# A change to a kernel

A Trainium2 kernel in Tile for eight cores. Each change is traced through the code before it is run; then its result is given, and at the end why.

## The inputs

From the reference program:

~~~python
kernel_name = 'mk_decoder_preln_d1_seqx_r4_8a57bb'
~~~

The reference program's inputs, by name, type and shape, before any split over the cores:

~~~text
x: bfloat16 [8, 100, 512]
ctx_2048: bfloat16 [8, 361, 512]
L0_attn_w_qkv: bfloat16 [1536, 512]
L0_attn_b_qkv: bfloat16 [1536]
L0_attn_w_out: bfloat16 [512, 512]
L0_attn_b_out: bfloat16 [512]
L0_xattn_Wq: bfloat16 [512, 512]
L0_xattn_bq: bfloat16 [512]
L0_xattn_Wk: bfloat16 [512, 512]
L0_xattn_bk: bfloat16 [512]
L0_xattn_Wv: bfloat16 [512, 512]
L0_xattn_bv: bfloat16 [512]
L0_xattn_Wo: bfloat16 [512, 512]
L0_xattn_bo: bfloat16 [512]
L0_ffn_gate_w: bfloat16 [8, 512]
L0_ffn_gate_b: bfloat16 [8]
L0_ffn_W1: bfloat16 [8, 256, 512]
L0_ffn_W2: bfloat16 [8, 512, 256]
L0_ffn_W3: bfloat16 [8, 256, 512]
L0_ffn_Ws1: bfloat16 [256, 512]
L0_ffn_Ws2: bfloat16 [512, 256]
L0_ffn_Ws3: bfloat16 [256, 512]
~~~

## The kernel

This version passes the check below.

~~~python
import math
import concourse.bass as bass
import concourse.tile as tile
from concourse import mybir
from concourse.kernels.custom_comms.operand import DstId, remote_transfer
from concourse.libnrt import (
    TRN2_NUM_CORES_PER_NODE,
    PhysicalAddress,
    get_dma_mask_from_physical,
    logical_to_physical_core_id,
)
BF = mybir.dt.bfloat16
F32 = mybir.dt.float32
ALU = mybir.AluOpType
ACT = mybir.ActivationFunctionType
AX = mybir.AxisListType
ET = mybir.EngineType
T = 100
C = 361
CP = 363
D = 512
E = 8
NEG = -1.0e30
EPS = 1e-5
LIMIT = 1.0e17
SC = 1.0 / math.sqrt(32.0)
KC = [(0, 121), (121, 120), (241, 120)]
BAT = ("core_a", "core_b", "hbm")
def input_shard_spec():
    return {"x": (BAT, None, None), "ctx_2048": (BAT, None, None)}
def gather_to_rank0(tc, everyA, everyB, mine):
    n = TRN2_NUM_CORES_PER_NODE
    def phys(lg, node4):
        return logical_to_physical_core_id(lg, node4, trn_type="TRN2")
    alike = all(phys(lg, 0) == phys(lg, 1) for lg in range(n))
    with tc.collective(replica_groups=[list(range(8))], shared_outs=[everyA[:], everyB[:]], sems=2) as cc:
        for arm in tc.SwitchCoreId([ET.Pool], n=n if alike else 4 * n):
            lg = arm.logical % n
            rank = lg % 8
            ids = [phys(lg - rank + r, arm.node_id_4) for r in range(8)]
            masks = [get_dma_mask_from_physical(p, ids[0]) for p in ids]
            pa = PhysicalAddress.from_phys(ids[0])
            cc.remote_dma_fused(
                [
                    remote_transfer(
                        dst_ids=[DstId(rid=pa.rid, pnc=pa.pnc)],
                        dma_engine_mask=masks[rank],
                        remote_sem=cc.sems[rank // 4].sem,
                        src=mine[:],
                        dst=(everyA, everyB)[rank // 4][:, rank % 4, :],
                    )
                ]
            )
            if rank == 0:
                for h, dst in enumerate((everyA, everyB)):
                    n_eng = sum(bin(m).count("1") for m in masks[4 * h : 4 * h + 4])
                    cc.wait_inc(cc.sems[h], n_eng, acquire=[dst[:]])
def kernel(tc, ins, outs):
    nc = tc.nc
    out = outs[0]
    ins = {k: (v[:] if len(v.shape) == 1 else v[:, :] if len(v.shape) == 2 else v[:, :, :]) for k, v in ins.items()}
    with (
        tc.sbuf_pool(name="w", bufs=1) as wp,
        tc.sbuf_pool(name="sb", bufs=1) as sb,
        tc.sbuf_pool(name="rot", bufs=2) as rot,
        tc.psum_pool(name="ps", bufs=1) as ps,
    ):
        ops = []
        def at(t, fn):
            ops.append((t, len(ops), fn))
        cnt = [0]
        def bk(shape, dt=F32):
            return pst("b", shape, dt, 6)
        def pst(tag, shape, dt=F32, bufs=1):
            cnt[0] += 1
            return ps.tile(shape, dt, name=f"{tag}{cnt[0]}", tag=tag, bufs=bufs)
        def mm(o, l, r, st, sp=False):
            nc.tensor.matmul(o, lhsT=l, rhs=r, start=st, stop=sp, skip_group_check=True)
        def rg(t, g):
            return t[32 * g : 32 * g + 32]
        def wtile(name, rows, cols):
            return wp.tile([128, cols // 128, rows], BF, name=name)
        P = {}
        with tc.manual_schedule(engines={ET.PE, ET.Activation, ET.DVE, ET.Pool, ET.SP}):
            x = sb.tile([T, D], BF, name="x")
            nc.sync.dma_start(out=x[:], in_=ins["x"][0])
            def wT(name, src, rows, cols, eng=nc.sync):
                t = wtile(name, rows, cols)
                eng.dma_start_transpose(out=t[:], in_=src)
                return t
            wk = wT("wk", ins["L0_attn_w_qkv"][512:1024, :], 512, 512)
            nc.scalar.preload_act_table_set("natural_log_exp_and_others")
            wq = wT("wq", ins["L0_attn_w_qkv"][0:512, :], 512, 512)
            ctx = sb.tile([121, 3, D], BF, name="ctx")
            wv = wT("wv", ins["L0_attn_w_qkv"][1024:1536, :], 512, 512)
            wo = wT("wo", ins["L0_attn_w_out"], 512, 512)
            xk = wT("xk", ins["L0_xattn_Wk"], 512, 512)
            xq = wT("xq", ins["L0_xattn_Wq"], 512, 512)
            xv = wT("xv", ins["L0_xattn_Wv"], 512, 512)
            xo = wT("xo", ins["L0_xattn_Wo"], 512, 512)
            ws1 = wT("ws1", ins["L0_ffn_Ws1"], 256, 512)
            ws3 = wT("ws3", ins["L0_ffn_Ws3"], 256, 512)
            ws2 = wT("ws2", ins["L0_ffn_Ws2"], 512, 256)
            w1, w3, w2, w2n = {}, {}, {}, {}
            order = [nc.alloc_registers(f"order{k}", engines=[ET.SP]) for k in range(E)]
            nsp = nc.alloc_registers("n_sp", engines=[ET.SP])
            def slot_load(k):
                e = bass.ds(P["order", k], 1)
                if k >= 3:
                    w2n[k] = wp.tile([128, 4, 256], BF, name=f"w2n_{k}")
                    nc.sync.dma_start(out=w2n[k][:], in_=ins["L0_ffn_W2"][e].rearrange("a (c p) i -> p (a c) i", p=128))
                w1[k] = wT(f"w1_{k}", ins["L0_ffn_W1"][e].rearrange("a i d -> (a i) d"), 256, 512)
                w3[k] = wT(f"w3_{k}", ins["L0_ffn_W3"][e].rearrange("a i d -> (a i) d"), 256, 512)
                if k < 3:
                    w2[k] = wT(f"w2_{k}", ins["L0_ffn_W2"][e].rearrange("a d i -> (a d) i"), 512, 256)
            ident = sb.tile([128, 128], BF, name="ident")
            nc.gpsimd.memset(ident[:], 1.0)
            nc.gpsimd.affine_select(
                out=ident[:], in_=ident[:], compare_op=ALU.is_equal, fill=0.0, base=0,
                pattern=[[-1, 128]], channel_multiplier=1,
            )
            ones = sb.tile([128, 128], BF, name="ones")
            nc.vector.memset(ones[:], 1.0)
            zeros = sb.tile([128, D], BF, name="zeros")
            nc.vector.memset(zeros[:], 0.0)
            B1 = sb.tile([128, D], BF, name="B1")
            nc.vector.memset(B1[:], 0.0)
            B = sb.tile([128, D], BF, name="B")
            nc.vector.memset(B[:], 0.0)
            gb = sb.tile([128, E], BF, name="gb")
            nc.gpsimd.dma_start(out=gb[:], in_=ins["L0_ffn_gate_b"].partition_broadcast(128))
            iop = sb.tile([128, 1], mybir.dt.int32, name="iop")
            nc.gpsimd.iota(iop[:], pattern=[[0, 1]], base=0, channel_multiplier=1)
            nc.gpsimd.dma_start(out=B1[0:3, :], in_=ins["L0_attn_b_qkv"].rearrange("(a n) -> a n", a=3))
            nc.gpsimd.dma_start(out=B1[3:4, :], in_=ins["L0_attn_b_out"].rearrange("(a n) -> a n", a=1))
            mkq = sb.tile([T, T], BF, name="mkq")
            nc.gpsimd.memset(mkq[:], 0.0)
            nc.gpsimd.affine_select(
                out=mkq[:], in_=mkq[:], compare_op=ALU.is_ge, fill=NEG, base=0,
                pattern=[[1, T]], channel_multiplier=-1,
            )
            ctxT = sb.tile([128, 4, CP], BF, name="ctxT")
            hot32 = sb.tile([128, T], BF, name="hot32")
            mine = sb.tile([128, D], BF, name="mine")
            everyA = sb.tile([128, 4, D], BF, name="everyA")
            everyB = sb.tile([128, 4, D], BF, name="everyB")
            gw = sb.tile([8, D], BF, name="gw")
            def ctxload(j):
                o, n = KC[j]
                nc.gpsimd.dma_start(out=ctx[0:n, j, :], in_=ins["ctx_2048"][0, o : o + n, :])
            def bload(row, nm):
                nc.gpsimd.dma_start(out=B[row : row + 1, :], in_=ins[nm].rearrange("(a n) -> a n", a=1))
            bload(5, "L0_xattn_bo")
            nc.gpsimd.memset(hot32[:], 0.0)
            nc.gpsimd.memset(hot32[32:33, :], 1.0)
            ctxload(0)
            bload(32, "L0_xattn_bq")
            nc.gpsimd.memset(mine[:], 0.0)
            ctxload(1)
            nc.gpsimd.memset(ctxT[:, :, 241:242], 0.0)
            nc.gpsimd.memset(ctxT[:, :, 362:363], 0.0)
            ctxload(2)
            nc.gpsimd.dma_start(out=gw[:], in_=ins["L0_ffn_gate_w"])
            bvB = sb.tile([121, D], BF, name="bvB")
            bm4 = sb.tile([128, 4], F32, name="bm4")
            nc.vector.tensor_reduce(
                out=bm4[:], in_=ident[:].rearrange("p (g c) -> p g c", g=4), axis=AX.X, op=ALU.add
            )
            bm = sb.tile([128, 4, T], BF, name="bm")
            nc.vector.tensor_copy(out=bm[:], in_=bm4[:].unsqueeze(2).to_broadcast([128, 4, T]))
            sel8 = sb.tile([128, 8, 128], BF, name="sel8")
            nc.vector.tensor_copy(out=sel8[:], in_=ident[:, 0:8].unsqueeze(2).to_broadcast([128, 8, 128]))
            gtop = sb.tile([128, E], F32, name="gtop")
            gidx = sb.tile([128, E], mybir.dt.uint32, name="gidx")
            gidf = sb.tile([128, E], F32, name="gidf")
            iopf = sb.tile([128, 1], F32, name="iopf")
            gcan = sb.tile([128, E], F32, name="gcan")
            gnf = sb.tile([128, 1], F32, name="gnf")
            gn = sb.tile([128, 1], mybir.dt.int32, name="gn")
            selE = sb.tile([128, E], BF, name="selE")
            def experts_order():
                nc.vector.max(out=gtop[:], in_=gb[:])
                nc.vector.tensor_scalar(
                    out=gcan[:], in0=gtop[:], scalar1=1.01, scalar2=gtop[:, 1:2], op0=ALU.add, op1=ALU.is_ge
                )
                nc.vector.tensor_reduce(out=gnf[:], in_=gcan[:], axis=AX.X, op=ALU.add)
                nc.vector.tensor_copy(out=gn[:], in_=gnf[:])
                nc.vector.max_index(out=gidx[:], in_max=gtop[:], in_values=gb[:])
            at(5.5, experts_order)
            def slot_sel():
                nc.gpsimd.tensor_copy(out=gidf[:], in_=gidx[:])
                nc.gpsimd.tensor_copy(out=iopf[:], in_=iop[:])
                nc.gpsimd.tensor_scalar(out=selE[:], in0=gidf[:], scalar1=iopf[:], scalar2=None, op0=ALU.is_equal)
            at(5.65, slot_sel)
            at(11.1, lambda: (nc.gpsimd.memset(everyA[:], 0.0), nc.gpsimd.memset(everyB[:], 0.0)))
            at(11.2, lambda: nc.gpsimd.dma_start(out=bvB[:], in_=ins["L0_xattn_bv"].partition_broadcast(121)))
            nreg = nc.alloc_registers("n", engines=[ET.PE, ET.Activation, ET.DVE, ET.Pool, ET.SP])
            by_eng = {r.engine: r for r in nreg}
            def n_load(eng):
                nc.reg_load(by_eng[eng], gn[0:1, 0:1])
            at(5.6, lambda: n_load(ET.Activation))
            at(21.99, lambda: n_load(ET.PE))
            at(15.35, lambda: n_load(ET.DVE))
            at(15.2, lambda: n_load(ET.Pool))
            def sp_regs():
                nc.reg_load([next(iter(r)) for r in order], gidx[0:1, 0:8])
                n_load(ET.SP)
                for k in range(E):
                    P["order", k] = nc.snap(order[k], engines=[ET.SP], donate=True, min_val=0, max_val=E - 1)
                slot_load(0)
                slot_load(1)
            at(10.0, sp_regs)
            st = sb.tile([T, 6], F32, name="st")
            mv = sb.tile([T, 2], F32, name="mv")
            l1 = sb.tile([T, 1], F32, name="l1")
            rs1 = sb.tile([T, 1], F32, name="rs1")
            xn = sb.tile([T, D], BF, name="xn")
            xT = sb.tile([128, 4, T], BF, name="xT")
            def f():
                nc.vector.bn_stats(out=st[:], in_=x[:])
                nc.vector.bn_aggr(out=mv[:], in_=st[:])
                nc.scalar.activation(l1[:], mv[:, 1:2], ACT.Ln, bias=EPS)
                nc.scalar.activation(rs1[:], l1[:], ACT.Exp, scale=-0.5)
                nc.vector.tensor_scalar(
                    out=xn[:], in0=x[:], scalar1=mv[:, 0:1], scalar2=rs1[:], op0=ALU.subtract, op1=ALU.mult
                )
                for hf in range(2):
                    pt = bk([128, 2, T], BF)
                    for k in range(2):
                        kk = 2 * hf + k
                        nc.tensor.transpose(pt[:, k, :], xn[:, 128 * kk : 128 * kk + 128], ident[0:T, 0:T])
                    if hf:
                        nc.scalar.copy(xT[:, 2:4], pt[:])
                    else:
                        nc.vector.tensor_copy(out=xT[:, 0:2], in_=pt[:])
            at(2.2, f)
            def warm(n, w=400):
                if "warm" not in P:
                    P["warm"] = pst("y", [128, D])
                for _ in range(n):
                    mm(P["warm"][:, 0:w], zeros[:, 0:128], zeros[:, 0:w], True, True)
            def warmb(n, w=400):
                p = bk([128, D])
                for _ in range(n):
                    mm(p[:, 0:w], zeros[:, 0:128], zeros[:, 0:w], True, True)
            at(21.85, lambda: warmb(2))
            at(21.95, lambda: warmb(1, 100))
            at(22.03, lambda: warmb(7))
            at(0.5, lambda: warm(7))
            at(2.15, lambda: warm(1))
            qz = sb.tile([128, 4, 4, T], BF, name="qz")
            kT = sb.tile([128, 4, T], BF, name="kT")
            pT = sb.tile([T, 4, 4, T], BF, name="pT")
            v = sb.tile([T, D], BF, name="v")
            def kproj():
                pk = bk([128, 4, T])
                for c in range(4):
                    for k in range(4):
                        mm(pk[:, c, :], wk[:, k, 128 * c : 128 * c + 128], xT[:, k, :], k == 0, k == 3)
                nc.scalar.copy(kT[:], pk[:])
            def qproj(c):
                pq = bk([128, T])
                for k in range(4):
                    mm(pq[:], wq[:, k, 128 * c : 128 * c + 128], xT[:, k, :], k == 0)
                mm(pq[:], B1[:, 128 * c : 128 * c + 128], sel8[:, 0, 0:T], False, True)
                masked(qz[:, c], pq, c == 1)
            def masked(dst, p, on_act):
                if on_act:
                    for g in range(4):
                        nc.scalar.activation(dst[:, g, :], p[:], ACT.Copy, scale=bm4[:, g : g + 1])
                else:
                    nc.vector.tensor_tensor(
                        out=dst, in0=p[:].unsqueeze(1).to_broadcast([128, 4, T]), in1=bm[:], op=ALU.mult
                    )
            def sview(c):
                return P["s", c][:]
            def smask(c):
                P["s", c] = bk([T, 4, T])
                mm(sview(c), ident[0:T, 0:T], mkq[:].unsqueeze(1).to_broadcast([T, 4, T]), True)
            def sself(c):
                mm(sview(c), kT[:, c, :], qz[:, c], False, True)
                nc.scalar.activation(pT[:, c], sview(c), ACT.Exp, scale=SC)
            def vproj(hf):
                cs = slice(256 * hf, 256 * hf + 256)
                p = bk([T, 256])
                for i in range(4):
                    mm(p[:], xT[:, i, :], wv[:, i, cs], i == 0)
                mm(p[:], sel8[:, 2, 0:T], B1[:, cs], False, True)
                if hf:
                    nc.vector.tensor_copy(out=v[:, cs], in_=p[:])
                else:
                    nc.scalar.copy(v[:, cs], p[:])
            at(2.0, lambda: smask(0))
            at(2.1, lambda: smask(1))
            at(4.8, kproj)
            at(5.70, lambda: qproj(0))
            at(5.80, lambda: qproj(1))
            at(5.90, lambda: qproj(2))
            at(6.00, lambda: sself(0))
            at(6.10, lambda: qproj(3))
            at(6.15, lambda: smask(2))
            at(6.20, lambda: sself(1))
            at(6.25, lambda: smask(3))
            at(6.40, lambda: sself(2))
            at(6.50, lambda: sself(3))
            at(6.60, lambda: vproj(0))
            at(6.70, lambda: vproj(1))
            def f():
                XT = P["XT"] = pst("xt", [128, 4, T])
                for o in range(4):
                    mm(XT[:, o, :], x[:, 128 * o : 128 * o + 128], ident[0:T, 0:T], o == 0)
            at(4.85, f)
            at(4.86, lambda: [mm(P["XT"][:, o, :], B1[:, 128 * o : 128 * o + 128], sel8[:, 3, 0:T], False) for o in range(4)])
            aT = sb.tile([128, 4, T], BF, name="aT")
            gx = sb.tile([128, 2, 5], F32, name="gx")
            def guard(i):
                nc.vector.tensor_reduce(
                    out=gx[:, 1, i : i + 1], in_=P["rg", i][:].rearrange("p a t -> p (a t)"), axis=AX.X, op=ALU.min
                )
            def recip(p, on_act, i):
                S = P["S", p]
                w = 1 if i > 2 else 2
                r = P["r", p] = P["rg", i] = rot.tile([128, w, T], F32, name=f"r{i}", bufs=1)
                if on_act:
                    lr = rot.tile([128, w, T], F32, name=f"lr{w}")
                    nc.scalar.activation(lr[:], S[:], ACT.Ln)
                    nc.scalar.activation(r[:], lr[:], ACT.Exp, scale=-1.0, accum_out=gx[:, 0, i : i + 1])
                else:
                    nc.vector.reciprocal(r[:], S[:])
            def nmul(p, dst):
                cs = slice(2 * p, 2 * p + 2) if dst is aT or p == 0 else slice(p + 1, p + 2)
                nc.vector.tensor_tensor(
                    out=dst[:, cs, :], in0=P["U", p][:], in1=P["r", p][:], op=ALU.mult
                )
            def sum1(c):
                if c % 2 == 0:
                    P["S", c // 2] = bk([128, 2, T])
                for g in range(4):
                    mm(rg(P["S", c // 2], g)[:, c % 2, :], ones[0:T, 0:32], pT[:, c, g, :], True, True)
            def pv1(c):
                if c % 2 == 0:
                    P["U", c // 2] = bk([128, 2, T])
                for g in range(4):
                    h = 4 * c + g
                    mm(rg(P["U", c // 2], g)[:, c % 2, :], v[:, 32 * h : 32 * h + 32], pT[:, c, g, :], True, True)
            def out1(c):
                for o in range(4):
                    mm(P["XT"][:, o, :], wo[:, c, 128 * o : 128 * o + 128], aT[:, c, :], False, c == 3)
            at(6.65, lambda: (sum1(0), sum1(1)))
            at(6.66, lambda: recip(0, True, 0))
            at(6.76, lambda: (sum1(2), sum1(3)))
            at(6.77, lambda: recip(1, True, 1))
            for c in range(4):
                at(10.0 + 0.1 * c, lambda c=c: pv1(c))
                if c % 2:
                    at(10.01 + 0.1 * c, lambda c=c: nmul(c // 2, aT))
                at(10.7 + 0.1 * c, lambda c=c: out1(c))
            k2 = sb.tile([128, 4, CP], BF, name="k2")
            v2 = sb.tile([121, 3, D], BF, name="v2")
            def ctxtr(j):
                o, n = KC[j]
                p = bk([128, 4, 122], BF)
                for k in range(4):
                    nc.tensor.transpose(p[:, k, 0:n], ctx[0:n, j, 128 * k : 128 * k + 128], ident[0:n, 0:n])
                if j < 3:
                    nc.vector.tensor_copy(out=ctxT[:, :, 121 * j : 121 * j + n], in_=p[:, :, 0:n])
                else:
                    nc.scalar.copy(ctxT[:, :, 121 * j : 121 * j + n], p[:, :, 0:n])
            for j in range(3):
                at((5.95, 6.605, 6.761)[j], lambda j=j: ctxtr(j))
            def k2proj(c, ks=range(4)):
                if 0 in ks:
                    P["k2", c] = bk([128, CP])
                p = P["k2", c]
                for k in ks:
                    mm(p[:], xk[:, k, 128 * c : 128 * c + 128], ctxT[:, k, :], k == 0, k == 3)
                if 3 in ks:
                    if c < 3:
                        nc.scalar.copy(k2[:, c, :], p[:])
                    else:
                        nc.vector.tensor_copy(out=k2[:, c, :], in_=p[:])
            at(11.4, lambda: k2proj(0, (0, 1)))
            at(11.65, lambda: k2proj(0, (3,)))
            at(11.7, lambda: normalized(0, x1T))
            at(11.8, lambda: k2proj(1))
            at(11.85, lambda: k2proj(2))
            at(11.86, lambda: k2proj(3, (0, 1)))
            def v2proj(j, k):
                if k == 0:
                    P["v2", j] = bk([121, D]) if j == 1 else pst("y", [121, D])
                p = P["v2", j]
                mm(p[:], ctxT[:, k, 121 * j : 121 * j + 121], xv[:, k, :], k == 0, k == 3)
                if k == 3:
                    nc.vector.tensor_tensor(out=v2[:, j, :], in0=p[:], in1=bvB[:], op=ALU.add)
            xb = [sb.tile([128, 4, T], BF, name=f"xb{i}") for i in range(2)]
            xcT = [sb.tile([128, 4, T], BF, name=f"xcT{i}") for i in range(2)]
            sq = [sb.tile([128, 4, T], BF, name=f"sq{i}") for i in range(2)]
            mhalf = sb.tile([128, T], F32, name="mhalf")
            at(1.0, lambda: nc.gpsimd.memset(mhalf[:], -0.5))
            rstd = [sb.tile([128, T], F32, name=f"rstd{i}") for i in range(2)]
            mrep = [sb.tile([128, T], BF, name=f"mrep{i}") for i in range(2)]
            onesd = sb.tile([128, 128], BF, name="onesd")
            at(1.0, lambda: nc.gpsimd.memset(onesd[:], 1.0 / D))
            msq = [sb.tile([128, T], F32, name=f"msq{i}") for i in range(2)]
            var = [sb.tile([128, T], F32, name=f"var{i}") for i in range(2)]
            def lnA(i):
                XT = P["XT"]
                mp = P["mp"] = bk([128, T])
                for hf in range(2):
                    hs = slice(2 * hf, 2 * hf + 2)
                    nc.scalar.copy(xb[i][:, hs], XT[:, hs])
                    nc.vector.tensor_tensor(out=sq[i][:, hs], in0=xb[i][:, hs], in1=xb[i][:, hs], op=ALU.mult)
                    if hf and i == 0:
                        k2proj(0, (2,))
                    for o in (2 * hf, 2 * hf + 1):
                        mm(mp[:], onesd[:], xb[i][:, o, :], o == 0, o == 3)
                nc.scalar.copy(mrep[i][:], mp[:])
                nc.scalar.activation(msq[i][:], mp[:], ACT.Square)
            def lnB(i):
                ss = bk([128, T])
                for o in range(4):
                    mm(ss[:], onesd[:], sq[i][:, o, :], o == 0, o == 3)
                nc.vector.scalar_tensor_tensor(
                    out=var[i][:], in0=ss[:], scalar=EPS, in1=msq[i][:], op0=ALU.add, op1=ALU.subtract
                )
                nc.vector.tensor_scalar(out=var[i][:], in0=var[i][:], scalar1=EPS, scalar2=None, op0=ALU.max)
                nc.gpsimd.tensor_tensor(out=rstd[i][:], in0=var[i][:], in1=mhalf[:], op=ALU.pow)
                nc.vector.tensor_tensor(
                    out=xcT[i][:], in0=xb[i][:], in1=mrep[i][:].unsqueeze(1).to_broadcast([128, 4, T]), op=ALU.subtract
                )
            q2 = sb.tile([128, 4, T], BF, name="q2")
            pT2 = sb.tile([121, 12, 4, T], BF, name="pT2")
            aT2 = sb.tile([128, 4, T], BF, name="aT2")
            at(11.5, lambda: lnA(0))
            def normalized(i, dst):
                lnB(i)
                for hf in range(2):
                    nc.vector.tensor_tensor(
                        out=dst[:, 2 * hf : 2 * hf + 2, :], in0=xcT[i][:, 2 * hf : 2 * hf + 2, :],
                        in1=rstd[i][:].unsqueeze(1).to_broadcast([128, 2, T]), op=ALU.mult,
                    )
            x1T = sb.tile([128, 4, T], BF, name="x1T")
            def q2proj(c):
                pq = bk([128, T])
                for k in range(4):
                    mm(pq[:], xq[:, k, 128 * c : 128 * c + 128], x1T[:, k, :], k == 0, k == 3)
                if c % 2:
                    nc.scalar.activation(q2[:, c, :], pq[:], ACT.Identity, bias=bqT[:, c : c + 1])
                else:
                    nc.vector.tensor_scalar(
                        out=q2[:, c, :], in0=pq[:], scalar1=bqT[:, c : c + 1], scalar2=None, op0=ALU.add
                    )
            def scores(Q, h):
                gs = (2 * h, 2 * h + 1)
                s = [bk([121, 4, T]) for _ in gs]
                for i in range(4):
                    c, j = divmod(4 * Q + i, 3)
                    for g in gs:
                        mm(s[g % 2][:, i, :], rg(k2, g)[:, c, 121 * j : 121 * j + 121], rg(q2, g)[:, c, :], True, True)
                for g in gs:
                    nc.scalar.activation(pT2[:, 4 * Q : 4 * Q + 4, g, :], s[g % 2][:], ACT.Exp, scale=SC)
            def part(c):
                return (0, c) if c < 2 else (c - 1, 0)
            def pv2(c):
                p, q = part(c)
                if c != 1:
                    P["U", p] = bk([128, 2 if c == 0 else 1, T])
                for j, (_, n) in enumerate(KC):
                    for g in range(4):
                        h = 4 * c + g
                        mm(
                            rg(P["U", p], g)[:, q, :], v2[0:n, j, 32 * h : 32 * h + 32],
                            pT2[0:n, 3 * c + j, g, :], j == 0, j == 2,
                        )
            def sum2(c):
                p, q = part(c)
                if c != 1:
                    P["S", p] = bk([128, 2 if c == 0 else 1, T])
                for j, (_, n) in enumerate(KC):
                    for g in range(4):
                        mm(
                            rg(P["S", p], g)[:, q, :], ones[0:n, 0:32], pT2[0:n, 3 * c + j, g, :], j == 0, j == 2
                        )
            def out2(c):
                if c == 0:
                    for o in range(4):
                        mm(P["XT"][:, o, :], B[:, 128 * o : 128 * o + 128], sel8[:, 5, 0:T], False)
                for o in range(4):
                    mm(P["XT"][:, o, :], xo[:, c, 128 * o : 128 * o + 128], aT2[:, c, :], False, c == 3)
            V = [(lambda j=j, k=k: v2proj(j, k)) for j in range(3) for k in range(4)]
            S4 = [(lambda Q=Q, h=h: scores(Q, h)) for Q in range(3) for h in range(2)]
            seq = [
                *[(lambda c=c: q2proj(c)) for c in range(4)],
                S4[0], S4[1], lambda: k2proj(3, (2, 3)), S4[2], V[0], V[1], S4[3], V[2], V[3], S4[4], *V[4:6],
                lambda: sum2(0), lambda: sum2(1), S4[5], *V[6:12],
                lambda: recip(0, True, 2), lambda: pv2(0), lambda: pv2(1),
                lambda: sum2(2), lambda: recip(1, True, 3), lambda: sum2(3), lambda: recip(2, True, 4),
                lambda: pv2(2), lambda: pv2(3),
                lambda: nmul(0, aT2), lambda: nmul(1, aT2), lambda: nmul(2, aT2), *[(lambda c=c: out2(c)) for c in range(4)],
            ]
            for i, fn in enumerate(seq):
                at(15.0 + 0.01 * i, fn)
            def yinit():
                for hf, tag in enumerate(("y", "xt")):
                    y = P["y", hf] = pst(tag, [T, 256])
                    for o in range(2):
                        mm(y[:, 128 * o : 128 * o + 128], xb[1][:, 2 * hf + o, :], ident[:], o == 0)
            at(22.01, yinit)
            x2T = sb.tile([128, 4, T], BF, name="x2T")
            at(21.9, lambda: lnA(1))
            at(22.0, lambda: normalized(1, x2T))
            gwT = sb.tile([128, 4, 8], BF, name="gwT")
            bqT = sb.tile([128, 4], F32, name="bqT")
            def f():
                pg = bk([128, 4, 9])
                for k in range(4):
                    mm(pg[:, k, 0:8], gw[0:8, 128 * k : 128 * k + 128], selE[0:8, :], True, True)
                    mm(pg[:, k, 8:9], B[:, 128 * k : 128 * k + 128], hot32[:, 0:1], True, True)
                nc.scalar.copy(gwT[:], pg[:, :, 0:8])
                nc.scalar.copy(bqT[:], pg[:, :, 8])
            at(10.02, f)
            gm = sb.tile([T, 1], F32, name="gm")
            ge = sb.tile([T, E], F32, name="ge")
            gs = sb.tile([T, 1], F32, name="gs")
            gr = sb.tile([T, 1], F32, name="gr")
            sc = sb.tile([T, E], F32, name="sc")
            bi = sb.tile([T, E], F32, name="bi")
            top = sb.tile([T, 8], F32, name="top")
            DWP = ((0, 2), (2, 2), (4, 4))
            dwR = {e0: sb.tile([T, ne, 128], BF, name=f"dwR{e0}") for e0, ne in DWP}
            dwB = sb.tile([128, E, T], BF, name="dwB")
            gok = sb.tile([128, 2, 5], BF, name="gok")
            gcnt = sb.tile([1, 1], mybir.dt.int32, name="gcnt")
            def gate(guards=False):
                pl = bk([128, 512])
                for k in range(4):
                    mm(pl[0:T, 0:E], x2T[:, k, :], gwT[:, k, :], k == 0, k == 3)
                nc.vector.tensor_reduce(out=gm[:], in_=pl[0:T, 0:E], axis=AX.X, op=ALU.max, negate=True)
                if guards:
                    guard(3)
                    guard(4)
                    nc.vector.tensor_scalar(out=gok[:, 0, :], in0=gx[:, 0], scalar1=LIMIT, scalar2=None, op0=ALU.is_lt)
                    nc.vector.tensor_scalar(
                        out=gok[:, 1, :], in0=gx[:, 1], scalar1=1.0 / LIMIT, scalar2=None, op0=ALU.is_gt
                    )
                nc.scalar.activation(ge[:], pl[0:T, 0:E], ACT.Exp, bias=gm[:], accum_out=gs[:])
                nc.scalar.preload_act_table_set("silu_and_others")
                nc.vector.reciprocal(gr[:], gs[:])
                nc.vector.scalar_tensor_tensor(
                    out=bi[:], in0=ge[:], scalar=gr[:], in1=gtop[0:T], op0=ALU.mult, op1=ALU.add
                )
                nc.vector.max(out=top[:], in_=bi[:])
                nc.vector.scalar_tensor_tensor(
                    out=sc[:], in0=bi[:], scalar=top[:, 1:2], in1=ge[:], op0=ALU.is_ge, op1=ALU.mult
                )
                for e0, ne in DWP:
                    (nc.gpsimd if e0 else nc.vector).tensor_scalar(
                        out=dwR[e0][:], in0=sc[:, e0 : e0 + ne].unsqueeze(2).to_broadcast([T, ne, 128]),
                        scalar1=gr[:], scalar2=1.0, op0=ALU.mult, op1=ALU.mult,
                    )
            at(23.0, lambda: gate(True))
            def guard_end():
                pc = bk([128, 512])
                for m in range(10):
                    mm(pc[0:1, 0:1], gok[:, m // 5, m % 5 : m % 5 + 1], ones[:, 0:1], m == 0, m == 9)
                nc.vector.tensor_copy(out=gcnt[:], in_=pc[0:1, 0:1])
            for i, t in enumerate((15.095, 15.145, 15.295)):
                at(t, lambda i=i: guard(i))
            at(23.62, guard_end)
            greg = nc.alloc_registers("guard", engines=[ET.PE, ET.Activation, ET.DVE, ET.Pool, ET.SP])
            g_eng = {r.engine: r for r in greg}
            def g_load(eng):
                nc.reg_load(g_eng[eng], gcnt[0:1, 0:1])
            at(24.95, lambda: g_load(ET.PE))
            at(24.95, lambda: g_load(ET.Activation))
            at(24.95, lambda: g_load(ET.DVE))
            at(24.95, lambda: g_load(ET.Pool))
            def gate2(e0, ne):
                pb = bk([128, ne, T])
                for e in range(ne):
                    mm(pb[:, e, :], dwR[e0][:, e, :], ident[0:T, 0:T], True, True)
                if e0:
                    nc.scalar.copy(dwB[:, e0 : e0 + ne, :], pb[:])
                else:
                    nc.vector.tensor_copy(out=dwB[:, e0 : e0 + ne, :], in_=pb[:])
            def wts(i):
                if i == 0:
                    return ws1, ws3, 0, ws2, 0
                return w1[i - 1], w3[i - 1], 0, w2[i - 1], 0
            def w2turn(k):
                w2[k] = wtile(f"w2_{k}", 512, 256)
                for q in range(2):
                    p = bk([128, 512], BF)
                    for c in range(4):
                        nc.tensor.transpose(p[:, 128 * c : 128 * c + 128], w2n[k][:, c, 128 * q : 128 * q + 128], ident[:])
                    if q:
                        nc.vector.tensor_copy(out=w2[k][:, q, :], in_=p[:])
                    else:
                        nc.scalar.copy(w2[k][:, q, :], p[:])
            def up(i):
                a1, a3, c0, _, _ = wts(i)
                hp = P["hp", i] = bk([128, 4, T])
                for q in range(4):
                    w = a1 if q < 2 else a3
                    for k in range(4):
                        mm(hp[:, q, :], w[:, k, c0 + 128 * (q % 2) : c0 + 128 * (q % 2) + 128], x2T[:, k, :], k == 0, k == 3)
            def silu(i):
                if ("sl", i) not in P:
                    sl = P["sl", i] = rot.tile([128, 2, T], BF, name="sl", bufs=9)
                    nc.scalar.activation(sl[:], P["hp", i][:, 0:2, :], ACT.Silu)
            def actf(i):
                hp = P["hp", i]
                silu(i)
                sl = P.pop(("sl", i))
                hT = P["hT", i] = rot.tile([128, 2, T], BF, name="hT", bufs=9)
                if i == 0:
                    nc.vector.tensor_tensor(out=hT[:], in0=sl[:], in1=hp[:, 2:4, :], op=ALU.mult)
                else:
                    t2 = rot.tile([128, 2, T], BF, name="t2", bufs=9)
                    nc.vector.tensor_tensor(
                        out=t2[:], in0=hp[:, 2:4, :], in1=dwB[:, i - 1, :].unsqueeze(1).to_broadcast([128, 2, T]),
                        op=ALU.mult,
                    )
                    nc.vector.tensor_tensor(out=hT[:], in0=sl[:], in1=t2[:], op=ALU.mult)
            def down(i):
                _, _, _, a2, d0 = wts(i)
                for hf in range(2):
                    for q in range(2):
                        mm(P["y", hf][:], P["hT", i][:, q, :], a2[:, q, d0 + 256 * hf : d0 + 256 * hf + 256], False)
            at(23.5, lambda: up(0))
            at(23.6, lambda: up(1))
            at(23.65, lambda: gate2(*DWP[0]))
            at(24.75, lambda: gate2(*DWP[1]))
            at(24.92, lambda: gate2(*DWP[2]))
            at(23.7, lambda: actf(0))
            at(23.71, lambda: silu(1))
            at(24.6, lambda: actf(1))
            at(24.7, lambda: up(2))
            at(24.8, lambda: down(0))
            at(24.9, lambda: actf(2))
            for _, _, fn in sorted(ops, key=lambda z: z[:2]):
                fn()
        n = nc.snap(nreg, donate=True, min_val=2, max_val=E)
        ENG = {ET.PE, ET.Activation, ET.DVE, ET.Pool, ET.SP}
        def more(k):
            if k == E:
                with tc.manual_schedule(engines=ENG):
                    down(k - 1)
                    down(k)
                return
            with tc.If(n > k, preferred_fallthrough_block=False) as cmp:
                with tc.manual_schedule(engines=ENG):
                    slot_load(k)
                    if k >= 3:
                        w2turn(k)
                    up(k + 1)
                    actf(k + 1)
                    down(k - 1)
                more(k + 1)
            with cmp.Else():
                with tc.manual_schedule(engines=ENG):
                    down(k - 1)
                    down(k)
        more(2)
        with tc.manual_schedule(engines=ENG):
            nc.vector.tensor_copy(out=mine[0:T, 0:256], in_=P["y", 0][:])
            nc.scalar.copy(mine[0:T, 256:512], P["y", 1][:])
            g_load(ET.SP)
            n_ok = nc.snap(greg, donate=True, min_val=0, max_val=1280)
        def exact():
            def layernorm_T(src, nme, dst):
                st = sb.tile([T, 6], F32, name=f"fst{nme}")
                mv = sb.tile([T, 2], F32, name=f"fmv{nme}")
                ln = sb.tile([T, 1], F32, name=f"fln{nme}")
                rs = sb.tile([T, 1], F32, name=f"frs{nme}")
                xn = sb.tile([T, D], BF, name=f"fxn{nme}")
                nc.vector.bn_stats(out=st[:], in_=src)
                nc.vector.bn_aggr(out=mv[:], in_=st[:])
                nc.scalar.activation(ln[:], mv[:, 1:2], ACT.Ln, bias=EPS)
                nc.scalar.activation(rs[:], ln[:], ACT.Exp, scale=-0.5)
                nc.vector.tensor_scalar(
                    out=xn[:], in0=src, scalar1=mv[:, 0:1], scalar2=rs[:], op0=ALU.subtract, op1=ALU.mult
                )
                p = bk([128, 4, T], BF)
                for k in range(4):
                    nc.tensor.transpose(p[:, k, :], xn[:, 128 * k : 128 * k + 128], ident[0:T, 0:T])
                nc.vector.tensor_copy(out=dst[:], in_=p[:])
            def projT(dst, w, src, bias=None, hot=None):
                p = bk([128, 4, T])
                for c in range(4):
                    for k in range(4):
                        mm(p[:, c, :], w[:, k, 128 * c : 128 * c + 128], src[:, k, :], k == 0, k == 3 and bias is None)
                    if bias is not None:
                        mm(p[:, c, :], bias[:, 128 * c : 128 * c + 128], hot, False, True)
                nc.vector.tensor_copy(out=dst[:], in_=p[:])
            def proj(w, src, hot, bias):
                p = bk([T, D])
                for k in range(4):
                    mm(p[:], src[:, k, :], w[:, k, :], k == 0)
                mm(p[:], hot, bias[:], False, True)
                return p
            def normalize(U, S, nme):
                r = sb.tile([128, 4, T], F32, name=f"fr{nme}")
                nc.vector.reciprocal(r[:], S[:])
                a = sb.tile([128, 4, T], BF, name=f"fa{nme}")
                nc.vector.tensor_tensor(out=a[:], in0=U[:], in1=r[:], op=ALU.mult)
                return a
            nc.scalar.preload_act_table_set("natural_log_exp_and_others")
            mqk = sb.tile([T, T], BF, name="fmqk")
            nc.gpsimd.memset(mqk[:], 0.0)
            nc.gpsimd.affine_select(
                out=mqk[:], in_=mqk[:], compare_op=ALU.is_ge, fill=NEG, base=0,
                pattern=[[-1, T]], channel_multiplier=1,
            )
            ind4 = sb.tile([128, 4], F32, name="find4")
            nc.vector.tensor_reduce(
                out=ind4[:], in_=ident[:].rearrange("p (g c) -> p c g", g=4)[:, 0:4, :], axis=AX.X, op=ALU.add
            )
            sel = sb.tile([128, 4, 128], BF, name="fsel")
            nc.vector.tensor_copy(out=sel[:], in_=ind4[:].unsqueeze(2).to_broadcast([128, 4, 128]))
            hot32 = sb.tile([128, T], BF, name="fhot")
            nc.gpsimd.memset(hot32[:], 0.0)
            nc.gpsimd.memset(hot32[32:33, :], 1.0)
            nm = sb.tile([T, 128], BF, name="fnm")
            nc.vector.memset(nm[:], 0.0)
            nm2 = sb.tile([T, 128], BF, name="fnm2")
            nc.vector.memset(nm2[:], 0.0)
            xT = sb.tile([128, 4, T], BF, name="fxT")
            layernorm_T(x[:], "1", xT)
            qT = sb.tile([128, 4, T], BF, name="fqT")
            kT = sb.tile([128, 4, T], BF, name="fkT")
            projT(qT, wq, xT, B1, sel8[:, 0, 0:T])
            projT(kT, wk, xT, B1, sel8[:, 1, 0:T])
            pv = proj(wv, xT, sel8[:, 2, 0:T], B1)
            v = sb.tile([T, D], BF, name="fv")
            nc.scalar.copy(v[:], pv[:])
            for g in range(4):
                s1 = bk([T, 4, T])
                mm(s1[:], ident[0:T, 0:T], mqk[:].unsqueeze(1).to_broadcast([T, 4, T]), True)
                for c in range(4):
                    mm(s1[:, c, :], rg(qT, g)[:, c, :], rg(kT, g)[:, c, :], False, True)
                nc.vector.tensor_reduce(
                    out=nm[:, 32 * g : 32 * g + 4], in_=s1[:], axis=AX.X, op=ALU.max, negate=True
                )
            pn = bk([128, T], BF)
            nc.tensor.transpose(pn[:], nm[:], ident[0:T, 0:T])
            nmT = sb.tile([128, T], BF, name="fnmT")
            nc.vector.tensor_copy(out=nmT[:], in_=pn[:])
            U = pst("xt", [128, 4, T])
            S = pst("y", [128, 4, T])
            for g in range(4):
                s2 = bk([T, 4, T])
                mm(s2[:], ident[0:T, 0:T], mkq[:].unsqueeze(1).to_broadcast([T, 4, T]), True)
                for c in range(4):
                    mm(s2[:, c, :], rg(kT, g)[:, c, :], rg(qT, g)[:, c, :], False)
                    mm(s2[:, c, :], rg(sel, g)[:, c, 0:T], rg(nmT, g), False, True)
                pg = rot.tile([T, 4, T], BF, name="fpT")
                nc.scalar.activation(pg[:], s2[:], ACT.Exp, scale=SC)
                for c in range(4):
                    h = 4 * c + g
                    mm(rg(U, g)[:, c, :], v[:, 32 * h : 32 * h + 32], pg[:, c, :], True, True)
                    mm(rg(S, g)[:, c, :], ones[0:T, 0:32], pg[:, c, :], True, True)
            po = proj(wo, normalize(U, S, "1"), sel8[:, 3, 0:T], B1)
            x1 = sb.tile([T, D], F32, name="fx1")
            nc.vector.tensor_tensor(out=x1[:], in0=po[:], in1=x[:], op=ALU.add)
            x1T = sb.tile([128, 4, T], BF, name="fx1T")
            layernorm_T(x1[:], "2", x1T)
            q2 = sb.tile([128, 4, T], BF, name="fq2")
            nc.vector.tensor_copy(out=k2[:, :, 241:242], in_=k2[:, :, 240:241])
            projT(q2, xq, x1T, B, hot32[:])
            U2 = pst("xt", [128, 4, T])
            S2 = pst("y", [128, 4, T])
            for c in range(4):
                for g in range(4):
                    s = bk([T, C + 1])
                    mm(s[:], rg(q2, g)[:, c, :], rg(k2, g)[:, c, 0 : C + 1], True, True)
                    nc.vector.tensor_reduce(
                        out=nm2[:, 32 * g + c : 32 * g + c + 1], in_=s[:], axis=AX.X, op=ALU.max, negate=True
                    )
                pn = bk([128, T], BF)
                nc.tensor.transpose(pn[:], nm2[:], ident[0:T, 0:T])
                nT = rot.tile([128, T], BF, name="fnT")
                nc.vector.tensor_copy(out=nT[:], in_=pn[:])
                for g in range(4):
                    h = 4 * c + g
                    for j, (o, n) in enumerate(KC):
                        s = bk([121, T])
                        mm(s[0:n], rg(k2, g)[:, c, 121 * j : 121 * j + n], rg(q2, g)[:, c, :], True)
                        mm(s[0:n], rg(sel, g)[:, c, 0:n], rg(nT, g), False, True)
                        pg = rot.tile([121, T], BF, name="fpT2", bufs=4)
                        nc.scalar.activation(pg[0:n], s[0:n], ACT.Exp, scale=SC)
                        mm(rg(U2, g)[:, c, :], v2[0:n, j, 32 * h : 32 * h + 32], pg[0:n], j == 0, j == 2)
                        mm(rg(S2, g)[:, c, :], ones[0:n, 0:32], pg[0:n], j == 0, j == 2)
            po = proj(xo, normalize(U2, S2, "2"), sel8[:, 5, 0:T], B)
            x2 = sb.tile([T, D], F32, name="fx2")
            nc.vector.tensor_tensor(out=x2[:], in0=po[:], in1=x1[:], op=ALU.add)
            layernorm_T(x2[:], "3", x2T)
            gate()
            for e0, ne in DWP:
                gate2(e0, ne)
            for hf, tag in enumerate(("y", "xt")):
                P["y", hf] = pst(tag, [T, 256])
                mm(P["y", hf][:], zeros[:, 0:T], zeros[:, 0:256], True)
            for i in range(9):
                if i > 2:
                    slot_load(i - 1)
                if i > 3:
                    w2turn(i - 1)
                up(i)
                actf(i)
                down(i)
            for hf in range(2):
                cs = slice(256 * hf, 256 * hf + 256)
                nc.vector.tensor_tensor(out=mine[0:T, cs], in0=P["y", hf][:], in1=x2[:, cs], op=ALU.add)
        with tc.If(n_ok != 1280, preferred_fallthrough_block=False):
            exact()
        nc.scalar.dma_start(out=out[0], in_=mine[0:T, :])
        gather_to_rank0(tc, everyA, everyB, mine)
        nc.sync.dma_start(out=out[1:4].rearrange("b s d -> s b d"), in_=everyA[0:T, 1:4, :])
        nc.scalar.dma_start(out=out[4:8].rearrange("b s d -> s b d"), in_=everyB[0:T, :, :])
~~~

## The check

Each version is built for the chip and then run in the instruction-level simulator with its race detector on. The run must end, and the outputs must be finite and agree with the reference within bounds. A version can fail by a data race, a semaphore race, a deadlock, NaN or inf, wrong values, a read of memory that it has not written, or a refusal by the build. The simulator fills memory that was never written with NaN and refuses most reads of bytes that still belong to an earlier tile. Tile gives a tile its slot at its first write; tiles of one tag take their slots in the order in which the code first writes them, while other ready work may be reordered; a deadlock over slots is found when the kernel is built. The race detector takes semaphore waits and drains, with what follows from them, as order. Queue order serves between TensorE's matmuls and transposes, except in the row-tile case below; on another engine it does not order a compute instruction's write after an earlier compute instruction's read, whatever the distance. It also counts as data races, when nothing orders them, two engines on one PSUM bank and 32-partition quadrant, reads included; two matmuls from different row tiles of one tiling mode into one bank and quadrant; and two Pool instructions in which different Q7 cores both read or both write the same 16 partitions, the cores being counted from each operand's start partition. A wait on an engine's compute instruction covers its earlier compute instructions. Most reads of SBUF or PSUM bytes last written under another tensor's name are refused, padding included.

## Change 1, to the kernel above

~~~diff
--- before.py
+++ after.py
@@ -162,12 +162,6 @@
             ctxload(2)
             nc.gpsimd.dma_start(out=gw[:], in_=ins["L0_ffn_gate_w"])
             bvB = sb.tile([121, D], BF, name="bvB")
-            bm4 = sb.tile([128, 4], F32, name="bm4")
-            nc.vector.tensor_reduce(
-                out=bm4[:], in_=ident[:].rearrange("p (g c) -> p g c", g=4), axis=AX.X, op=ALU.add
-            )
-            bm = sb.tile([128, 4, T], BF, name="bm")
-            nc.vector.tensor_copy(out=bm[:], in_=bm4[:].unsqueeze(2).to_broadcast([128, 4, T]))
             sel8 = sb.tile([128, 8, 128], BF, name="sel8")
             nc.vector.tensor_copy(out=sel8[:], in_=ident[:, 0:8].unsqueeze(2).to_broadcast([128, 8, 128]))
             gtop = sb.tile([128, E], F32, name="gtop")
@@ -248,7 +242,8 @@
             at(22.03, lambda: warmb(7))
             at(0.5, lambda: warm(7))
             at(2.15, lambda: warm(1))
-            qz = sb.tile([128, 4, 4, T], BF, name="qz")
+            qT = sb.tile([128, 4, T], BF, name="qT")
+            bqS = sb.tile([128, 4], F32, name="bqS")
             kT = sb.tile([128, 4, T], BF, name="kT")
             pT = sb.tile([T, 4, 4, T], BF, name="pT")
             v = sb.tile([T, D], BF, name="v")
@@ -258,28 +253,35 @@
                     for k in range(4):
                         mm(pk[:, c, :], wk[:, k, 128 * c : 128 * c + 128], xT[:, k, :], k == 0, k == 3)
                 nc.scalar.copy(kT[:], pk[:])
+            def qbias():
+                p = bk([128, 4])
+                for c in range(4):
+                    mm(p[:, c : c + 1], B1[:, 128 * c : 128 * c + 128], sel8[:, 0, 0:1], True, True)
+                nc.vector.tensor_copy(out=bqS[:], in_=p[:])
             def qproj(c):
                 pq = bk([128, T])
                 for k in range(4):
-                    mm(pq[:], wq[:, k, 128 * c : 128 * c + 128], xT[:, k, :], k == 0)
-                mm(pq[:], B1[:, 128 * c : 128 * c + 128], sel8[:, 0, 0:T], False, True)
-                masked(qz[:, c], pq, c == 1)
-            def masked(dst, p, on_act):
-                if on_act:
-                    for g in range(4):
-                        nc.scalar.activation(dst[:, g, :], p[:], ACT.Copy, scale=bm4[:, g : g + 1])
+                    mm(pq[:], wq[:, k, 128 * c : 128 * c + 128], xT[:, k, :], k == 0, k == 3)
+                if c % 2:
+                    nc.scalar.activation(qT[:, c, :], pq[:], ACT.Identity, bias=bqS[:, c : c + 1])
                 else:
-                    nc.vector.tensor_tensor(
-                        out=dst, in0=p[:].unsqueeze(1).to_broadcast([128, 4, T]), in1=bm[:], op=ALU.mult
+                    nc.vector.tensor_scalar(
+                        out=qT[:, c, :], in0=pq[:], scalar1=bqS[:, c : c + 1], scalar2=None, op0=ALU.add
                     )
-            def sview(c):
-                return P["s", c][:]
-            def smask(c):
-                P["s", c] = bk([T, 4, T])
-                mm(sview(c), ident[0:T, 0:T], mkq[:].unsqueeze(1).to_broadcast([T, 4, T]), True)
-            def sself(c):
-                mm(sview(c), kT[:, c, :], qz[:, c], False, True)
-                nc.scalar.activation(pT[:, c], sview(c), ACT.Exp, scale=SC)
+            def smask(hf, b):
+                s = P["s", hf, b] = pst("y", [T, 2, 2, T]) if (hf, b) == (1, 0) else bk([T, 2, 2, T])
+                mm(s[:], ident[0:T, 0:T], mkq[:].unsqueeze(1).unsqueeze(1).to_broadcast([T, 2, 2, T]), True)
+            def sself(hf):
+                for ci in range(2):
+                    c = 2 * hf + ci
+                    for g in range(2):
+                        for b in range(2):
+                            h = g + 2 * b
+                            mm(P["s", hf, b][:, ci, g, :], rg(kT, h)[:, c, :], rg(qT, h)[:, c, :], False, True)
+                for b in range(2):
+                    nc.scalar.activation(
+                        pT[:, 2 * hf : 2 * hf + 2, 2 * b : 2 * b + 2, :], P["s", hf, b][:], ACT.Exp, scale=SC
+                    )
             def vproj(hf):
                 cs = slice(256 * hf, 256 * hf + 256)
                 p = bk([T, 256])
@@ -290,19 +292,16 @@
                     nc.vector.tensor_copy(out=v[:, cs], in_=p[:])
                 else:
                     nc.scalar.copy(v[:, cs], p[:])
-            at(2.0, lambda: smask(0))
-            at(2.1, lambda: smask(1))
+            at(2.0, lambda: smask(0, 0))
+            at(2.1, lambda: smask(0, 1))
             at(4.8, kproj)
-            at(5.70, lambda: qproj(0))
-            at(5.80, lambda: qproj(1))
-            at(5.90, lambda: qproj(2))
-            at(6.00, lambda: sself(0))
-            at(6.10, lambda: qproj(3))
-            at(6.15, lambda: smask(2))
-            at(6.20, lambda: sself(1))
-            at(6.25, lambda: smask(3))
-            at(6.40, lambda: sself(2))
-            at(6.50, lambda: sself(3))
+            at(4.87, qbias)
+            at(4.88, lambda: smask(1, 0))
+            at(4.89, lambda: smask(1, 1))
+            for c in range(4):
+                at(5.9 + 0.1 * c, lambda c=c: qproj(c))
+            at(6.3, lambda: sself(0))
+            at(6.4, lambda: sself(1))
             at(6.60, lambda: vproj(0))
             at(6.70, lambda: vproj(1))
             def f():
@@ -367,7 +366,7 @@
                 else:
                     nc.scalar.copy(ctxT[:, :, 121 * j : 121 * j + n], p[:, :, 0:n])
             for j in range(3):
-                at((5.95, 6.605, 6.761)[j], lambda j=j: ctxtr(j))
+                at((6.35, 6.78, 10.15)[j], lambda j=j: ctxtr(j))
             def k2proj(c, ks=range(4)):
                 if 0 in ks:
                     P["k2", c] = bk([128, CP])
@@ -395,8 +394,7 @@
             xb = [sb.tile([128, 4, T], BF, name=f"xb{i}") for i in range(2)]
             xcT = [sb.tile([128, 4, T], BF, name=f"xcT{i}") for i in range(2)]
             sq = [sb.tile([128, 4, T], BF, name=f"sq{i}") for i in range(2)]
-            mhalf = sb.tile([128, T], F32, name="mhalf")
-            at(1.0, lambda: nc.gpsimd.memset(mhalf[:], -0.5))
+            ln = [sb.tile([128, T], F32, name=f"ln{i}") for i in range(2)]
             rstd = [sb.tile([128, T], F32, name=f"rstd{i}") for i in range(2)]
             mrep = [sb.tile([128, T], BF, name=f"mrep{i}") for i in range(2)]
             onesd = sb.tile([128, 128], BF, name="onesd")
@@ -420,11 +418,10 @@
                 ss = bk([128, T])
                 for o in range(4):
                     mm(ss[:], onesd[:], sq[i][:, o, :], o == 0, o == 3)
-                nc.vector.scalar_tensor_tensor(
-                    out=var[i][:], in0=ss[:], scalar=EPS, in1=msq[i][:], op0=ALU.add, op1=ALU.subtract
-                )
-                nc.vector.tensor_scalar(out=var[i][:], in0=var[i][:], scalar1=EPS, scalar2=None, op0=ALU.max)
-                nc.gpsimd.tensor_tensor(out=rstd[i][:], in0=var[i][:], in1=mhalf[:], op=ALU.pow)
+                nc.vector.tensor_tensor(out=var[i][:], in0=ss[:], in1=msq[i][:], op=ALU.subtract)
+                nc.vector.tensor_scalar(out=var[i][:], in0=var[i][:], scalar1=0.0, scalar2=None, op0=ALU.max)
+                nc.scalar.activation(ln[i][:], var[i][:], ACT.Ln, bias=EPS)
+                nc.scalar.activation(rstd[i][:], ln[i][:], ACT.Exp, scale=-0.5)
                 nc.vector.tensor_tensor(
                     out=xcT[i][:], in0=xb[i][:], in1=mrep[i][:].unsqueeze(1).to_broadcast([128, 4, T]), op=ALU.subtract
                 )
@@ -516,9 +513,9 @@
                 for k in range(4):
                     mm(pg[:, k, 0:8], gw[0:8, 128 * k : 128 * k + 128], selE[0:8, :], True, True)
                     mm(pg[:, k, 8:9], B[:, 128 * k : 128 * k + 128], hot32[:, 0:1], True, True)
+                nc.scalar.copy(bqT[:], pg[:, :, 8])
                 nc.scalar.copy(gwT[:], pg[:, :, 0:8])
-                nc.scalar.copy(bqT[:], pg[:, :, 8])
-            at(10.02, f)
+            at(11.87, f)
             gm = sb.tile([T, 1], F32, name="gm")
             ge = sb.tile([T, E], F32, name="ge")
             gs = sb.tile([T, 1], F32, name="gs")
~~~

### Trace

1. The hunks in order.
 - `bm4`, `bm` removed (SBUF masks).
 - `qz` becomes `qT` [128,4,T] BF; `bqS` [128,4] F32 is new.
 - `qbias` is new: one "b" bank, written to `bqS`. `qproj` loses its bias matmul and `masked`.
 - `smask(hf, b)` makes [T,2,2,T] tiles, one of them of tag "y". `sself(hf)` multiplies 32-partition slices of `kT` and `qT` into them.
 - The schedule moves: `qbias` 4.87, `smask(1,*)` 4.88/4.89, `qproj` 5.9 to 6.2, `sself` 6.3/6.4.
 - `ctxtr` moves to 6.35, 6.78, 10.15.
 - `mhalf` is replaced by `ln[i]`; `lnB` computes rstd with Ln and Exp on ScalarE.
 - The `bqT`/`gwT` block moves from 10.02 to 11.87, copies swapped.

2. Removed names. `bm4` was read only in `masked`, `bm` likewise; both readers go too. `qz` was read only in the old `sself`. `mhalf` was read only by the removed `pow`. `exact` defines its own `ind4`, `sel`, `qT` (tile "fqT"). No dangling name.

3. `qbias`. `mm(p[:, c : c + 1], B1[:, 128 * c : ...], sel8[:, 0, 0:1], True, True)` takes row 0 of `B1`, the q bias, and column c of the bank receives it. Each start clears bits only, not data, so the four columns survive. The VectorE copy writes all of `bqS` before `qproj` at 5.9. `B1` was memset whole, then rows 0 to 3 were loaded, so no byte is unwritten.

4. `qproj`. For c = 0: four matmuls with k = 0 starting and k = 3 stopping, then `tensor_scalar` with `scalar1=bqS[:, 0:1]`, PSUM in, SBUF out. For c = 1 and 3: `ACT.Identity` with a [128,1] bias pointer. Both are legal operands. All four slices of `qT` are written before `sself(0)` at 6.3.

5. Slots of "b" (6). First writes: s00, s01, two `pt`, `pk`, `qbias`, s11, four `pq`. Does s11, the seventh, wait for s00, which is freed only at 6.3? The base already first-wrote its seventh such tile (`qproj(1)` at 5.80) while both its early masks were held until 6.00 and 6.20, so slots come from whichever is free. Here `pt`, `pk` and `qbias` are released by copies issued earlier. At most s00, s01, s11 are held while the `pq` tiles rotate through three. s10 sits in "y" after `warm`'s last use at 2.15. No cycle there.

6. `smask`. s[:] has 2·2·100 = 400 fp32 columns, 1600 B, one bank. The first matmul has K = 100 and M = 100 and starts the bank over all four quadrants, setting bits on every column later used. The moving operand broadcasts `mkq` with two zero-step dims. The later `start=False` matmuls therefore add. Head mapping: `h = g + 2*b`, and the Exp writes `pT[:, 2hf:2hf+2, 2b:2b+2, :]`, so slot 2b+g holds head h. Values are right in intent.

7. `sself(0)` by hand, listing (bank b, row slice).
 - c=0, g=0: b=0 gives h=0, partitions 0 to 31, into s00 columns [0,0,:]; b=1 gives h=2, partitions 64 to 95, into s01.
 - c=0, g=1: b=0 gives h=1, partitions 32 to 63, into s00 columns [0,1,:]; b=1 gives h=3, partitions 96 to 127, into s01.
 - c=1: the same four. Last trip: h=3 into s01 [1,1,:].
 Question: do two row tiles share a bank? Yes. s00 receives row tiles 0 and 1; s01 receives row tiles 2 and 3. The outputs start at partition 0 with M = 100, so both touch quadrants 0 to 3.

8. Does anything order them? Both are TensorE instructions with K = 32 and M = 100, hence one tiling mode. The Trainium skill's PSUM page states that two TensorE writes from different row tiles of one mode into one bank and quadrant raise a collision, 1004 at four or more fp32 columns, and disjoint columns are no protection since the bank is the unit. Between h=0 and h=1 into s00 stands only an h=2 matmul into s01, with no wait: the operands `kT` and `qT` are ready for all, and no reader of s00 comes between. Tile gives two TensorE instructions only queue order, and the check does not accept queue order across row tiles. Alternating b separates neighbours by one matmul, which is not an order.

9. Comparison with the code that stays. `scores` allocates `s = [bk(...) for _ in gs]` and sends g to `s[g % 2]`, so each bank sees one row group. `exact` makes a fresh `s1` or `s2` per g. The new `sself` is the only place where one tile takes two row groups. Step 7 therefore stands for `sself(1)` as well, with s10 ("y") and s11.

10. `lnB`. `tensor_tensor` has one PSUM input (`ss`) and one SBUF input, then max with 0.0, Ln with bias EPS, and Exp with scale -0.5: positive argument at least 1e-5, finite. `ln[i]` is written before it is read. Ln and Exp are of the preloaded set; the silu preload comes only at 23. Closed.

11. `ctxtr` at 10.15 ends before `k2proj(0)` at 11.4; its "b" tile is held only until its copy. The block at 11.87 writes `bqT` before `q2proj` at 15.0 and `gwT` before 23. `selE` and `gw` are written long before. Closed.

12. Forecast: the arithmetic, slots and operands hold, but every `sself` call writes each score bank from two row tiles with no wait between, on every schedule and in the main path. The race detector is expected to report a PSUM conflict there before any value is compared.

Verdict before the run: it fails with a data race (chance of passing: 5 in 100).

### Result

The version failed with a data race.

~~~text
concourse.bass_interp.WorkerRaceCondition: Worker process crashed during simulation: 1 (exit code 1), 2 (exit code 1), 3 (exit code 1), 4 (exit code 1), 5 (exit code 1), 6 (exit code 1), 7 (exit code 1), 8 (exit code 1)
Worker 1 raised bass_rust.PsumBankConflict: PSUM bank conflict (core 0): PE WRITE(b2_245) and the earlier PE WRITE(b2_245) both use PSUM bank 1, partitions 0-31, and nothing orders them: the earlier instruction is PE instruction #122 and engine PE is only synchronized with PE instructions through #96. PSUM collision: two Tensor Engine matmuls from different row tiles (stationary operands at SBUF partitions 0 and 32, tiling mode 32x128) write the same PSUM bank quadrant (partitions 0-99 and 0-99) without ordering. The PE array runs different row tiles of one tiling mode concurrently; on trn2 th [cut]
Prior Instruction I-333 :  PE Matmult out=[dt.float32@b2_245_set:[[400, 100], [1, 100]]] in=[dt.bfloat16@qT_190_set:[[400, 32], [1, 100]], dt.bfloat16@kT_192_set:[[400, 32], [1, 100]]] start_tensor_calc=False stop_tensor_calc=True tile_size=(32, 128) tile_position=(0, 0) ldweights=False  layer=timed_kernel
Current Instruction I-335 :  PE Matmult out=[dt.float32@b2_245_set+100:[[400, 100], [1, 100]]] in=[dt.bfloat16@qT_190_set+12800:[[400, 32], [1, 100]], dt.bfloat16@kT_192_set+12800:[[400, 32], [1, 100]]] start_tensor_calc=False stop_tensor_calc=True tile_size=(32, 128) tile_position=(32, 0) ldweights=False  layer=timed_kernel
Prior Instruction Traceback:
File "kernel.py", line 639, in kernel
fn()
File "kernel.py", line 303, in <lambda>
at(6.3, lambda: sself(0))
File "kernel.py", line 280, in sself
mm(P["s", hf, b][:, ci, g, :], rg(kT, h)[:, c, :], rg(qT, h)[:, c, :], False, True)
File "kernel.py", line 7
~~~

## Trying a fix

Steps 7 and 8 already found this fault. The message's pair, #122 and the later write in `b2_245` with operands at partitions 0 and 32, is h=0 and h=1 in `s00`. A repair must give every score bank one row group; step 9's `scores` does so.

~~~diff
--- before.py
+++ after.py
@@ -270,17 +270,13 @@
                     )
             def smask(hf, b):
-                s = P["s", hf, b] = pst("y", [T, 2, 2, T]) if (hf, b) == (1, 0) else bk([T, 2, 2, T])
-                mm(s[:], ident[0:T, 0:T], mkq[:].unsqueeze(1).unsqueeze(1).to_broadcast([T, 2, 2, T]), True)
+                s = P["s", hf, b] = pst("y", [T, 4, T]) if (hf, b) == (1, 0) else bk([T, 4, T])
+                mm(s[:], ident[0:T, 0:T], mkq[:].unsqueeze(1).to_broadcast([T, 4, T]), True)
             def sself(hf):
-                for ci in range(2):
-                    c = 2 * hf + ci
-                    for g in range(2):
-                        for b in range(2):
-                            h = g + 2 * b
-                            mm(P["s", hf, b][:, ci, g, :], rg(kT, h)[:, c, :], rg(qT, h)[:, c, :], False, True)
+                for c in range(4):
+                    for b in range(2):
+                        h = 2 * hf + b
+                        mm(P["s", hf, b][:, c, :], rg(kT, h)[:, c, :], rg(qT, h)[:, c, :], False, True)
                 for b in range(2):
-                    nc.scalar.activation(
-                        pT[:, 2 * hf : 2 * hf + 2, 2 * b : 2 * b + 2, :], P["s", hf, b][:], ACT.Exp, scale=SC
-                    )
+                    nc.scalar.activation(pT[:, :, 2 * hf + b, :], P["s", hf, b][:], ACT.Exp, scale=SC)
             def vproj(hf):
                 cs = slice(256 * hf, 256 * hf + 256)
~~~

Each of the four score tiles now takes row group 2·hf+b alone, for all four c, so its TensorE writes after the mask share one row tile. The tile count, the 400 columns, the tags and the first-write order stay. The two Exp calls per half fill `pT[:, :, h, :]`, and both halves together cover `pT` before `sum1`. The remaining risk is a second fault that the early stop hid, in the moved `ctxtr` calls or in `lnB`. Chance of passing: 87 in 100.

The patched version passed the check.

The pass confirms that one row group per score bank removes the conflict, and values agree, though not on a chip. It cures the fault without added waits. It gives up an overlap: `sum1(0)` now depends on the Exp calls of both halves, and `sself(0)` on all four `qproj` calls. "A repair must give every score bank one row group" is too strict: a wait between row groups would also order them. No other place needs mending.

## Why change 1 failed

The rule is on the Trainium skill's PSUM page: different row tiles of one tiling mode may not write one bank and quadrant unordered. Disjoint columns do not help. A chip would be harmed too: the skill gives error 1004 at four or more fp32 columns, and here each matmul writes 100. The kernel before the change multiplied full 128-row `kT` and `qz`, so it had no row tiles there.

The trace in hindsight. The forecast was right, by the true cause. One false statement: step 2 says "`bm4` was read only in `masked`". It was also read by `in_=bm4[:].unsqueeze(2)`, the copy that built `bm`; that line is removed as well, so no name dangles. The run stopped at the first conflicting pair, so a conflict in `sself(1)` was not run. The failing run does not settle the trace's conclusions on `lnB` (step 10) and the moved blocks (step 11). The patched version leaves the lines of steps 10 and 11 as they were, changes `smask` and `sself` but first-writes the score tiles at the same times and under the same tags, and passed in the simulator.

To carry over. When a masked full-row matmul is replaced by 32-partition slices of both operands, check for each PSUM bank and 32-partition quadrant that all the sliced matmuls of one tiling mode into it use one row group, or that a wait or an explicit drain stands between those of different row groups; alternating banks is neither.
